# A change to a kernel

A Trainium2 kernel in raw Bass. Each change is traced through the code before it is run; then its result is given, and at the end why.

## The inputs

From the reference program:

~~~python
kernel_name = 'mk_flamingo_gated_d4_seqx_r8_309f21'
~~~

The reference program's inputs, by name, type and shape:

~~~text
x: float32 [2, 512, 128]
ctx_1024: float32 [2, 77, 128]
mask_Bx1xSxS2_if1: int32 [2, 1, 512, 77]
g_xattn: float32 [4]
g_ffn: float32 [4]
L0_xattn_w_sim: float32 [384]
L0_xattn_b_sim: float32 [1]
L0_xattn_W_qv: float32 [512, 128]
L0_xattn_b_qv: float32 [128]
L0_ffn_w1_shared: float32 [128, 512]
L0_ffn_w2_shared: float32 [512, 128]
L0_ffn_w1_routed: float32 [8, 128, 512]
L0_ffn_w2_routed: float32 [8, 512, 128]
L0_ffn_w_router: float32 [128, 8]
L1_xattn_Wq: float32 [128, 1024]
L1_xattn_Wk: float32 [128, 1024]
L1_xattn_Wv: float32 [128, 1024]
L1_xattn_Wo: float32 [1024, 128]
L1_ffn_w1: float32 [512, 128]
L1_ffn_b1: float32 [512]
L1_ffn_w2: float32 [128, 512]
L1_ffn_b2: float32 [128]
L2_xattn_Wq: float32 [128, 128]
L2_xattn_Wk: float32 [128, 128]
L2_xattn_Wv: float32 [128, 128]
L2_xattn_Wo: float32 [128, 128]
L2_xattn_bo: float32 [128]
L2_ffn_w_gate: float32 [512, 128]
L2_ffn_w_up: float32 [512, 128]
L2_ffn_w_down: float32 [128, 512]
L3_xattn_Wq: float32 [128, 128]
L3_xattn_bq: float32 [128]
L3_xattn_Wk: float32 [128, 128]
L3_xattn_bk: float32 [128]
L3_xattn_Wv: float32 [128, 128]
L3_xattn_bv: float32 [128]
L3_ffn_Wr: float32 [128, 8]
L3_ffn_br: float32 [8]
L3_ffn_W1: float32 [8, 128, 512]
L3_ffn_b1: float32 [8, 512]
L3_ffn_W2: float32 [8, 512, 128]
L3_ffn_b2: float32 [8, 128]
~~~

## The kernel

This version passes the check below. Parts that the changes do not touch are left out, as marked.

~~~python
from contextlib import ExitStack
import numpy as np
import concourse.bass as bass
from concourse import mybir
ALU = mybir.AluOpType
ACT = mybir.ActivationFunctionType
F32 = mybir.dt.float32
BF16 = mybir.dt.bfloat16
F32R = mybir.dt.float32r
I32 = mybir.dt.int32
U32 = mybir.dt.uint32
AX = mybir.AxisListType.X
RMAX = bass.bass_isa.ReduceOp.max
RADD = bass.bass_isa.ReduceOp.add
P = 128
B, SEQ, D = 2, 512, 128
TB = SEQ // P
T = B * TB
R = 77
E = 8
FF = 512
C = FF // P
H = 16
HR = H * R
CH = -(-HR // P)
HB = 512 // R
HEADS = [(h, min(h + HB, H)) for h in range(0, H, HB)]
DH1, DH2 = 64, D // H
# ... lines 29 to 42 stand in the diff
    def __init__(self, banks, full, free, keys):
        self.banks, self.full_sems, self.free_sems = banks, full, free
        self.use = {k: (i % len(banks), i // len(banks)) for i, k in enumerate(keys)}
        assert len(self.use) == len(keys)
    def bank(self, key):
        return self.banks[self.use[key][0]]
    def full(self, key):
        return self.full_sems[self.use[key][0]]
    def free(self, key):
        return self.free_sems[self.use[key][0]]
# ... lines 53 to 56 left out
    def filled(self, key):
        return self.full(key), self.use[key][1] + 1
    def freed(self, key):
        return self.free(key), self.use[key][1] + 1
def bank_keys():
    s = ["cb0"]
    o = []
# ... lines 64 to 78 stand in the diff
    s += [("sh", 0, c) for c in range(C)]
    t += [("v2", b, i) for b in range(B) for i in range(len(TCH))]
# ... lines 81 to 88 left out
    for layer in ("L1x", "L2x"):
# ... lines 90 to 108 left out
    t += [("lnT", "L3x", b) for b in range(B)]
    s += [("s3", b) for b in range(B)]
# ... lines 111 to 117 stand in the diff
    return s, t, o
def program(nc, a, out):
    ctx = ExitStack()
    with ctx:
        def sb(name, shape, dt=F32):
            return ctx.enter_context(nc.sbuf_tensor(name, shape, dt))
        def sem(name):
            return ctx.enter_context(nc.semaphore(name))
        x = sb("x", [P, T, D])
        ctx_rows = sb("ctx_rows", [R, B, D])
        ctxT = sb("ctxT", [P, B, R])
        gates = sb("gates", [P, 8])
        simw = sb("simw", [P, 3])
        b_sim = sb("b_sim", [1, 1])
        wqv0 = sb("wqv0", [P, 4, D])
# ... lines 133 to 137 left out
        wqT1 = sb("wqT1", [P, H * DH1 // P, D])
        wkv1 = sb("wkv1", [P, 2, H * DH1])
        wo1 = sb("wo1", [P, H * DH1 // P, D])
# ... lines 141 to 149 left out
        wr3 = sb("wr3", [P, E])
        br3 = sb("br3", [1, E])
        b1_3 = sb("b1_3", [P, E, C])
        ident = sb("ident", [P, P])
        identb = sb("identb", [P, P], BF16)
        ones = sb("ones", [P, P])
        iota8 = sb("iota8", [P, E])
        iotaj = sb("iotaj", [P, NB])
# ... lines 158 to 166 stand in the diff
        n1 = sb("n1", [P, B, CH, D])
# ... lines 168 to 171 left out
        m3 = sb("m3", [P, B * R])
        cb3 = sb("cb3_row", [1, B * R])
# ... lines 174 to 181 left out
        wsc = sb("wsc", [P, 20])
# ... lines 183 to 189 stand in the diff
        att_all = sb("att_all", [P, B * TB * (R + P)])
        att = att_all[:, 0:B * TB * R].rearrange("p (b t r) -> p b t r", b=B, t=TB)
        attT = att_all[0:R, B * TB * R:].rearrange("r (b n) -> r b n", b=B)
# ... lines 193 to 195 left out
        hqT, prodT = hq_prod[:, 0, :, :], hq_prod[:, 1, :, :]
        bat = sb("bat", [P, B, 12])
        wb0 = sb("wb0", [P, B, D])
# ... lines 199 to 210 left out
        pos = sb("pos", [P, K2, T], U32)
        eidf = sb("eidf", [P, NB])
        eid = sb("eid", [P, NB], U32)
        hT = sb("hT", [P, 2, C, TB * P])
        acc = sb("acc", [P, B, TB, D])
# ... lines 216 to 219 left out
        hmax = sb("hmax", [P, B * C + 2])
# ... lines 221 to 227 stand in the diff
        b1s = sb("b1s", [P, B, C])
        pr = sb("pr", [P, 3, HR])
# ... lines 230 to 235 left out
        guT = hqb[:, :, :].rearrange("p c n -> p (c n)").rearrange("p (t c k) -> p t c k", t=T, c=C)
# ... lines 237 to 242 stand in the diff
        w2s = acc[:, :, :, :].rearrange("p b t d -> p b (t d)")
# ... lines 244 to 257 stand in the diff
               hq_prod[:, :, :, :].rearrange("p w b n -> p (w b n)")[:, 0:HR]]
        b2_flat = m1[:, :, :].rearrange("p b n -> p (b n)")[0:1, 0:E * D]
# ... lines 260 to 265 left out
                        [sem(f"{name}{i}_free") for i in range(len(part))], keys)
# ... lines 267 to 275 stand in the diff
            return ld_sem[name], 16 * DMAS[name]
        const_ready = sem("const_ready")
        pool_step = sem("pool_step")
# ... lines 279 to 282 left out
        zero_ready = sem("zero_ready")
        xg_zero = sem("xg_zero")
# ... lines 285 to 300 stand in the diff
        bmax_ready = sem("bmax_ready")
# ... lines 302 to 308 stand in the diff
        p_exp = sem("p_exp")
# ... lines 310 to 322 left out
        x_final = sem("x_final")
# ... lines 324 to 329 stand in the diff
            if n % TB == TB - 1:
                return O.filled((layer, n // TB))
# ... lines 332 to 335 left out
        def _(sp):
            def ld(name, dst, src):
# ... lines 338 to 351 stand in the diff
            ld("l1x", wqT1[:, :, :], a["wqT1"])
            ld("l1x", wo1[:, :, :], a["wo1"])
# ... lines 354 to 357 left out
            ld("l3x", row_bv3[:, :], a["bv3"])
            ld("shared", experts[:, E, 0, :], a["w1_s"])
# ... lines 360 to 366 stand in the diff
            ld("l1f", b2_1[:, :], a["b2_1"].partition_broadcast(P))
            ld("l2f", fw_gu[:, :, :], a["fw_gu"])
# ... lines 369 to 372 left out
            def weights(j):
                if j >= NW:
                    sp.wait_ge(*O.filled(("dn", j - NW)))
                e = sp.value_load(eid[0:1, j:j + 1], min_val=0, max_val=E - 1)
                sp.dma_start(experts[:, j % NW, :, :].rearrange("p w n -> p (w n)"),
# ... lines 378 to 394 stand in the diff
            sp.wait_ge(*O.filled(("L1x", B - 1)))
            ld("l3f", b2_flat, a["b2_3"])
            outr = out.rearrange("b (t p) d -> p (b t) d", p=P)
            for b in range(B):
                sp.wait_ge(x_final, b + 1)
                sp.dma_start(outr[:, b * TB:b * TB + TB, :], x[:, b * TB:b * TB + TB, :]).then_inc(stored, 16)
            sp.wait_ge(stored, 16 * B)
        @block.gpsimd
# ... lines 403 to 422 stand in the diff
            pool.tensor_copy(identb[:, :], ident[:, :]).then_inc(const_ready, 1)
# ... lines 424 to 432 stand in the diff
            def add_bias(layer, bias, gate):
                first = (B + 1) * (layer == "L2x")
# ... lines 435 to 438 left out
                for b in range(B):
                    rows = x[:, b * TB:b * TB + TB, :]
# ... lines 441 to 443 left out
            def weight_totals():
                pool.wait_ge(wstat_ready, 1)
                pool.partition_all_reduce(wall[:, 0:2], wstat[:, 0:2], P, RMAX)
                pool.partition_all_reduce(wall[:, 2:5], wstat[:, 2:5], P, RADD).then_inc(wall_ready, 1)
            def normalise(layer):
                for n in range(T):
                    pool.wait_ge(p_recip, T * (layer == "L2x") + n + 1)
                    v = pr4[n % 4].rearrange("p (h r) -> p h r", h=H)
                    pool.tensor_tensor(v, v, psums[:, n % 4, 1, :].unsqueeze(2).to_broadcast([P, H, R]),
# ... lines 453 to 480 stand in the diff
                act.wait_ge(*ring_.filled(key))
                act.activation(dst, src, ACT.Copy).then_inc(ring_.free(key), 1)
            def copy_chunks(key, dst, c0, c1):
                bank = TR.bank(key)
                act.wait_ge(*TR.filled(key))
# ... lines 486 to 491 left out
                ins.then_inc(TR.free(key), 1)
            def transposed(layer, b):
                copy_out(TR, ("lnT", layer, b), lnTf[:, b * SEQ:b * SEQ + SEQ], TR.bank(("lnT", layer, b))[:, :])
# ... lines 495 to 500 stand in the diff
                for i in range(3):
# ... lines 502 to 507 left out
            for b in range(B):
                act.wait_ge(*S.freed(("sim", b)))
                act.activation(att[:, b, :, :], att[:, b, :, :], ACT.Exp).then_inc(att_exp, 1)
# ... lines 511 to 531 stand in the diff
            act.activation(k3T[:, :], S.bank("k3")[:, 0:B * R], ACT.Identity, bias=b3x[:, 1:2]).then_inc(S.free("k3"), 1)
# ... lines 533 to 566 left out
            def attention(layer, scale):
                base = T * (layer == "L2x")
# ... lines 569 to 623 left out
            for b in range(B):
                act.wait_ge(*S.freed(("s3", b)))
                act.activation(att[:, b, :, :], att[:, b, :, :], ACT.Exp, scale=D ** -0.5).then_inc(att_exp, 1)
# ... lines 627 to 633 stand in the diff
                    key = ("h3", b, c)
                    act.wait_ge(*S.filled(key))
                    act.activation(hT[:, b, c, :], S.bank(key)[:, :], ACT.Relu,
                                   bias=b1s[:, b, c:c + 1]).then_inc(S.free(key), 1)
        @block.tensor
        def _(pe):
            def acquire(ring_, key):
# ... lines 641 to 652 stand in the diff
                bank = acquire(TR, key)[:, :].bitcast(BF16)
                pe.wait_ge(xq_ready, B * (layer == "L2f") + b + 1)
                for t in range(TB):
                    ins = pe.transpose(bank[:, t * P:t * P + P], xqb[:, b * TB + t, :], identb[:, :])
                ins.then_inc(TR.full(key), 1)
# ... lines 658 to 675 left out
            pe.wait_ge(*loaded("wk1"))
# ... lines 677 to 679 left out
            pe.wait_ge(*S.freed("cb0"))
# ... lines 681 to 693 stand in the diff
                    for h in range(h0, h1):
                        p0, c = DH1 * (h // NK1), h % NK1
# ... lines 696 to 701 stand in the diff
                pe.matmul(bank[:, 0:1], ones[:, :], bat[:, b, 2:3], start=True, stop=True)
                for t in range(TB):
# ... lines 704 to 730 stand in the diff
                pe.wait_ge(*S.freed("k3"))
                pe.matmul(bank[:, 0:B * R], w3x[:, 0, :], k3T[:, :], start=True, stop=True)
                pe.matmul(bank[0:1, B * R:2 * B * R], b3x[:, 0:1], k3T[:, :], start=True, stop=True).then_inc(S.full("m3"), 1)
                bank = acquire(S, "v3")
                for b in range(B):
# ... lines 736 to 744 stand in the diff
                    ins = pe.matmul(bank[:, t * E:t * E + E], lnT[:, b * TB + t, :], w_router[:, :], start=True, stop=True)
# ... lines 746 to 751 stand in the diff
            pe.matmul(bank[:, 0:T * E], before[:, :], takenf, start=True, stop=False)
            for i in range(1, T):
                pe.matmul(bank[:, i * E:T * E], onesb[:, :], takenf[:, 0:(T - i) * E], start=False, stop=i == T - 1)
# ... lines 755 to 762 stand in the diff
            pe.matmul(bank[:, B * R:2 * B * R], w2x[:, 2, :], ctxTf, start=True, stop=True).then_inc(S.full("kv2"), 1)
            pe.wait_ge(*loaded("l3x"))
            bank = acquire(S, "k3")
            pe.matmul(bank[:, 0:B * R], w3x[:, 1, :], ctxTf, start=True, stop=True).then_inc(S.full("k3"), 1)
            pe.wait_ge(*S.freed(("n1T", len(HALVES) - 1)))
# ... lines 768 to 785 left out
            def group(g):
# ... lines 787 to 793 stand in the diff
                pe.wait_ge(*TR.freed(("xgT", j // 4)))
                pe.wait_ge(w_loaded[j % NW], 16 * (j // NW + 1))
# ... lines 796 to 943 left out
            for b in range(B):
                transpose_rows("L3x", b)
# ... lines 946 to 955 stand in the diff
                pe.wait_ge(att_ready, B + b + 1)
                for t in range(TB):
                    ins = pe.transpose(bank[0:R, t * P:t * P + P], att[:, b, t, :], ident[:, :])
                ins.then_inc(TR.full(("aT3", b)), 1)
            for b in range(B):
# ... lines 961 to 965 left out
                ins.then_inc(O.full(("L3x", b)), 1)
            for b in range(B):
# ... lines 968 to 982 stand in the diff
                    bank = acquire(S, ("h3", b, c))
                    pe.wait_ge(*lnT_done("L3f", b))
                    pe.matmul(bank[:, :], w1s[:, b, c * P:c * P + P], lnTf[:, b * SEQ:b * SEQ + SEQ],
                              start=True, stop=True).then_inc(S.full(("h3", b, c)), 1)
# ... lines 987 to 998 stand in the diff
            steps = [0]
            def step(ins):
# ... lines 1001 to 1023 stand in the diff
                rows = x[:, b * TB:b * TB + TB, :]
                dve.wait_ge(*O.filled(key))
                dve.scalar_tensor_tensor(rows, O.bank(key)[:, :].rearrange("p (t d) -> p t d", t=TB),
                                         G[:, gate:gate + 1], rows, ALU.mult, ALU.add).then_inc(O.free(key), 1)
# ... lines 1028 to 1035 left out
            dve.tensor_scalar(cb0[:, :], S.bank("cb0")[0:1, 0:B * R], b_sim[:, 0:1], None, ALU.add).then_inc(S.free("cb0"), 1)
# ... lines 1037 to 1067 left out
            for b in range(B):
# ... lines 1069 to 1074 stand in the diff
                                  ALU.mult).then_inc(S.free(("hc", b)), 1)
# ... lines 1076 to 1090 stand in the diff
                dve.wait_ge(*S.filled(key))
                dve.tensor_copy(logits[:, b * TB:b * TB + TB, :],
                                S.bank(key)[:, 0:TB * E].rearrange("p (t e) -> p t e", t=TB)).then_inc(S.free(key), 1)
                dve.wait_ge(*S.freed(key))
# ... lines 1095 to 1156 left out
            def add_shared(b):
                key = ("shy", b)
                rows = x[:, b * TB:b * TB + TB, :]
                dve.wait_ge(*O.filled(key))
                dve.scalar_tensor_tensor(rows, O.bank(key)[:, :].rearrange("p (t d) -> p t d", t=TB), G[:, 4:5], rows,
# ... lines 1162 to 1169 stand in the diff
                                                   ALU.mult, ALU.add)
# ... lines 1171 to 1186 left out
            def attention(layer, finish):
                base = T * (layer == "L2x")
# ... lines 1189 to 1221 left out
            for b in range(B):
                rows = ln[:, b * TB:b * TB + TB, :]
# ... lines 1224 to 1243 left out
            for b in range(B):
                key = ("L1f", b)
                q, rows = qtmp[:, b, :, :], x[:, b * TB:b * TB + TB, :]
# ... lines 1247 to 1306 left out
                softmax_out(b, B + b + 1)
# ... lines 1308 to 1321 stand in the diff
                e = dve.value_load(top3i[0:1, b, 0:1], min_val=0, max_val=E - 1)
                dve.tensor_copy(w1s[:, b, :], ex_flat[:, bass.ds(e * (2 * FF), FF)])
# ... lines 1324 to 1326 left out
            for b in range(B):
                rows, key = x[:, b * TB:b * TB + TB, :], ("L3f", b)
# ... lines 1329 to 1331 left out
def layout(i):
    def rows(w, n):
# ... lines 1334 to 1372 left out
~~~

## The check

Each version is built for the chip and then run in the instruction-level simulator with its race detector on. The run must end, and the outputs must be finite and agree with the reference within bounds. A version can fail by a data race, a semaphore race, a deadlock, NaN or inf, wrong values, a read of memory that it has not written, or a refusal by the build. The simulator fills memory that was never written with NaN and refuses most reads of bytes that still belong to an earlier tile. The race detector takes semaphore waits and drains, with what follows from them, as order. Queue order serves between TensorE's matmuls and transposes, except in the row-tile case below; on another engine it does not order a compute instruction's write after an earlier compute instruction's read, whatever the distance. It also counts as data races, when nothing orders them, two engines on one PSUM bank and 32-partition quadrant, reads included; two matmuls from different row tiles of one tiling mode into one bank and quadrant; and two Pool instructions in which different Q7 cores both read or both write the same 16 partitions, the cores being counted from each operand's start partition. A wait on an engine's compute instruction covers its earlier compute instructions. Most reads of SBUF or PSUM bytes last written under another tensor's name are refused, padding included.

## Change 1, to the kernel above

~~~diff
--- before.py
+++ after.py
@@ -29,14 +29,14 @@
 NK1 = H * DH1 // P
 K2 = 2
 NB = (SEQ * B * K2 + E * (P - 1)) // P
-NW = E
+NW = 5
+W = D + 4
 GRP = [(g, min(g + 4, NB)) for g in range(0, NB, 4)]
 HALVES = [(h, min(h + 3, half + H // 2)) for half in (0, H // 2) for h in range(half, half + H // 2, 3)]
 TCH = [(c, min(c + 4, CH)) for c in range(0, CH, 4)]
 EPS = 1e-5
 MAGIC = 1.5 * 2.0 ** 23
 MASKED = -(2.0 ** 100)
-GUESS = 1593268703.0
 QP = 127.0
 LAYERS = ["L0x", "L0f", "L1x", "L1f", "L2x", "L2f", "L3x", "L3f"]
 class Ring:
@@ -64,15 +64,18 @@
     t = [("lnT", "L0x", b) for b in range(B)]
     s += [("kv1", 0, i) for i in range(3)]
     s += [("sim", b) for b in range(B)]
-    s += [("hc", b) for b in range(B)]
+    s += ["cw1"]
     t += [("aT0", b) for b in range(B)]
     s += [("hq", b) for b in range(B)]
+    s += [("hc", b) for b in range(B)]
     o += [("L0x", b) for b in range(B)]
+    s += [("kv1", 1, i) for i in range(3)]
     t += [("lnT", "L0f", b) for b in range(B)]
-    s += [("router", b) for b in range(B)]
-    s += [("kv1", 1, i) for i in range(3)]
+    s += [("router", 0)]
+    s += [("m1", i) for i in range(len(HALVES) // 2)]
+    s += [("router", 1)]
     s += ["rank"]
-    s += [("m1", i) for i in range(len(HALVES))]
+    s += [("m1", i) for i in range(len(HALVES) // 2, len(HALVES))]
     s += [("n1T", i) for i in range(len(HALVES))]
     s += ["kv2", "k3", "m3", "v3"]
     t += [("n1", b, i) for b in range(B) for i in range(len(TCH))]
@@ -111,7 +114,6 @@
     t += [("aT3", b) for b in range(B)]
     o += [("L3x", b) for b in range(B)]
     t += [("lnT", "L3f", b) for b in range(B)]
-    s += [("mean", b) for b in range(B)]
     s += [("pick", b) for b in range(B)]
     s += [("h3", b, c) for b in range(B) for c in range(C)]
     o += [("L3f", b) for b in range(B)]
@@ -158,9 +160,9 @@
         before = sb("before", [P, P], BF16)
         onesb = sb("onesb", [P, P], BF16)
         headmask = sb("headmask", [P, H])
-        inv_seq = sb("inv_seq", [P, 1])
         magic = sb("magic", [P, 1])
         G = sb("G", [P, 8])
+        minus_half = sb("minus_half", [P, TB])
         m0 = sb("m0", [P, B, R])
         cb0 = sb("cb0_row", [1, B * R])
         m1 = sb("m1", [P, B, HR])
@@ -183,7 +185,7 @@
         bn = sb("bn", [P, T, 6])
         mv = sb("mv", [P, T, 2])
         rstd = sb("rstd", [P, T])
-        newton = sb("newton", [P, B, 3, TB])
+        var = sb("var", [P, B, TB])
         ln = sb("ln", [P, T, D])
         lnT = sb("lnT", [P, T, P])
         lnTf = lnT[:, :, :].rearrange("p t n -> p (t n)")
@@ -221,7 +223,7 @@
         hall = sb("hall", [P, 2])
         tsc = sb("tsc", [P, 8, T])
         gub = sb("gub", [P, 2, FF], BF16)
-        mean3 = sb("mean3", [P, B])
+        sum3 = sb("sum3", [P, B])
         sc3 = sb("sc3", [1, B, 8])
         top3 = sb("top3", [1, B, 8])
         top3i = sb("top3i", [1, B, 8], U32)
@@ -237,6 +239,7 @@
         qtmp = wqT1[:, :, :].rearrange("p (b t) d -> p b t d", b=B)
         b2s = wb0[0:1, :, :]
         mask = att_all[:, 0:B * TB * R].rearrange("p (n r) -> p n r", r=R).bitcast(I32)
+        cw1 = hqT[0:R, 0, 0:B * D].rearrange("r (b d) -> r b d", b=B)
         q2T = hqT
         o2T = hqT
         w1s = prodT
@@ -244,14 +247,17 @@
         ctxTf = ctxT[:, :, :].rearrange("p b r -> p (b r)")
         ex_flat = experts[:, :, :, :].rearrange("p e w n -> p (e w n)")
         b1_flat = b1_3[:, :, :].rearrange("p e c -> p (e c)")
-        xs = pr[:, :, :].rearrange("p n c -> p (n c)")[:, 0:NB * D].rearrange("p (j d) -> p j d", j=NB)
+        xs = ex_flat[:, NW * 2 * FF:NW * 2 * FF + NB * W].rearrange("p (j d) -> p j d", j=NB)
+        back = xs.bitcast(U32)
         prTf = prT[:, :, :, :].rearrange("p n c k -> p (n c k)")
         xgT = prTf[:, 0:2 * 4 * P].rearrange("p (g n) -> p g n", g=2)
         hb = prTf[:, 2 * 4 * P:2 * 4 * P + 3 * C * P].rearrange("p (n c k) -> p n c k", n=3, c=C)
         gy = ex_flat[:, 0:K2 * T * D].rearrange("p (k t d) -> p k t d", k=K2, t=T)
         ysb = acc[:, 0, :, :]
-        zero = acc[:, 1, 0, :]
-        past = acc[:, 1, 1:3, :].rearrange("p a d -> p (a d)")[:, 0:NB * E].rearrange("p (j e) -> p j e", j=NB)
+        lnk = prTf[:, 0:T * W].rearrange("p (t d) -> p t d", t=T)
+        lnk1 = prTf[:, T * W:2 * T * W].rearrange("p (t d) -> p t d", t=T)
+        zero = acc[:, 1, 0:2, :].rearrange("p a d -> p (a d)")[:, 0:W]
+        past = acc[:, 1, 2:4, :].rearrange("p a d -> p (a d)")[:, 0:NB * E].rearrange("p (j e) -> p j e", j=NB)
         nT = pr[:, 1:1 + B, :]
         pr4 = [pr[:, 0, :], pr[:, 1, :], pr[:, 2, :], att_all[:, 0:HR]]
         v2T = [wkv1[:, :, :].rearrange("p w n -> p (w n)")[:, 0:HR],
@@ -267,9 +273,9 @@
         S = ring("S", banks[0:4], s_keys)
         TR = ring("T", banks[4:6], t_keys)
         O = ring("O", banks[6:8], o_keys)
-        xg = nc.dram_tensor("xg", (NB * P, D), F32, kind="Internal").ap()
-        yg = nc.dram_tensor("yg", (NB * P, D), F32, kind="Internal").ap()
-        DMAS = {"x0": 1, "x1": 1, "ctx": 4, "gates": 2, "l0x": 3, "wk1": 1, "l1x": 3, "l2x": 2, "l3x": 3, "mask": 1,
+        xg = nc.dram_tensor("xg", (NB * P, W), F32, kind="Internal").ap()
+        yt = nc.dram_tensor("yt", (1 + K2 * T * P, D), F32, kind="Internal").ap()
+        DMAS = {"x0": 1, "x1": 1, "ctx": 3, "gates": 2, "l0x": 4, "wk1": 1, "l1x": 3, "l2x": 2, "l3x": 3, "mask": 1,
                 "l1f": 4, "l2f": 2, "l3f": 6, "shared": 2}
         ld_sem = {n: sem("loaded_" + n) for n in DMAS}
         def loaded(name):
@@ -285,16 +291,19 @@
         taken_ready = sem("taken_ready")
         pos_ready = sem("pos_ready")
         eid_ready = sem("eid_ready")
-        scattered = sem("scattered")
+        scattered = [sem(f"scattered{i}") for i in range(T // 2)]
         xs_loaded = [sem(f"xs{g}_loaded") for g in range(len(GRP))]
         w_loaded = [sem(f"w{i}_loaded") for i in range(NW)]
         y_stored = [sem(f"y{i}_stored") for i in range(4)]
-        gathered = [sem(f"gathered{t}") for t in range(T)]
+        y_back = [sem(f"y_back{b}") for b in range(B)]
+        rows_copied = sem("rows_copied")
         pen_ready = sem("pen_ready")
         wstat_ready = sem("wstat_ready")
         wall_ready = sem("wall_ready")
         wq_ready = sem("wq_ready")
         ln_ready = sem("ln_ready")
+        var_ready = sem("var_ready")
+        rstd_ready = sem("rstd_ready")
         xq_ready = sem("xq_ready")
         att_exp = sem("att_exp")
         att_ready = sem("att_ready")
@@ -302,7 +311,6 @@
         bmax_all = sem("bmax_all")
         bat_sub = sem("bat_sub")
         bat_exp = sem("bat_exp")
-        prod_ready = sem("prod_ready")
         wb0_ready = sem("wb0_ready")
         gap_ready = sem("gap_ready")
         gap_exp = sem("gap_exp")
@@ -324,6 +332,8 @@
         stored = sem("stored")
         def ln_done(layer, b):
             return ln_ready, 2 * LAYERS.index(layer) + b + 1
+        def var_done(layer, b):
+            return var_ready, 2 * LAYERS.index(layer) + b + 1
         def lnT_done(layer, b):
             return TR.freed(("lnT", layer, b))
         def pT_read(layer, n):
@@ -338,14 +348,10 @@
                 sp.dma_start(dst, src).then_inc(ld_sem[name], 16)
             xr = a["x"].rearrange("b (t p) d -> p (b t) d", p=P)
             ld("x0", x[:, 0:TB, :], xr[:, 0:TB, :])
-            ld("ctx", ctxT[:, :, :], a["ctxT"])
-            ld("ctx", simw[:, :], a["simw"])
             ld("x1", x[:, TB:T, :], xr[:, TB:T, :])
+            ld("l0x", wqv0[:, :, :], a["wqv0"])
             ld("wk1", wkv1[:, 0, :], a["wk1"])
             ld("mask", mask[:, :, :], a["mask"].rearrange("b (t p) r -> p (b t) r", p=P))
-            ld("ctx", ctx_rows[:, :, :], a["ctx_rows"])
-            ld("ctx", b_sim[:, :], a["b_sim"])
-            ld("l0x", wqv0[:, :, :], a["wqv0"])
             ld("l0x", bqv0[:, :], a["bqv0"].partition_broadcast(P))
             ld("l0x", w_router[:, :], a["w_router"])
             ld("l1x", wkv1[:, 1, :], a["wv1"])
@@ -360,7 +366,7 @@
             ld("shared", experts[:, E, 1, :], a["w2_s"])
             sp.wait_ge(zero_ready, 1)
             sp.dma_start(xg.rearrange("(j p) d -> p j d", p=P),
-                         zero.unsqueeze(1).to_broadcast([P, NB, D])).then_inc(xg_zero, 16)
+                         zero.unsqueeze(1).to_broadcast([P, NB, W])).then_inc(xg_zero, 16)
             ld("l1f", fw1[:, :], a["fw1"])
             ld("l1f", fw2[:, :, :], a["fw2"])
             ld("l1f", fb1[:, :], a["fb1"])
@@ -378,17 +384,22 @@
                              a["w12_0"][bass.ds(e * P, P), :]).then_inc(w_loaded[j % NW], 16)
             sp.wait_ge(eid_ready, 1)
             for j in range(NW):
+                if j > 0:
+                    sp.wait_ge(scattered[j - 1], 16 * 2 * K2)
                 weights(j)
-            sp.wait_ge(scattered, 16 * K2 * T)
-            sp.wait_ge(*TR.filled(("n1", B - 1, len(TCH) - 1)))
             for g, (j0, j1) in enumerate(GRP):
                 sp.dma_start(xs[:, j0:j1, :],
                              xg[j0 * P:j1 * P, :].rearrange("(j p) d -> p j d", p=P)).then_inc(xs_loaded[g], 16)
-            for j in range(NB):
-                if j + NW < NB:
-                    weights(j + NW)
-                sp.wait_ge(*O.freed(("dn", j)))
-                sp.dma_start(yg[j * P:j * P + P, :], ysb[:, j % 4, :]).then_inc(y_stored[j % 4], 16)
+            for j in range(NW, NB):
+                weights(j)
+            sp.wait_ge(*O.filled(("dn", NB - 1)))
+            for i in range(4):
+                sp.wait_ge(y_stored[i], 16 * len(range(i, NB, 4)))
+            for b in range(B):
+                for k in range(K2):
+                    r = 1 + k * T * P + b * SEQ
+                    sp.dma_start(gy[:, k, b * TB:b * TB + TB, :],
+                                 yt[r:r + SEQ, :].rearrange("(t p) d -> p t d", p=P)).then_inc(y_back[b], 16)
             sp.wait_ge(*ln_done("L1x", B - 1))
             ld("l3f", experts[:, 0:E, 0, :], a["w1_3"])
             ld("l3f", experts[:, 0:E, 1, :], a["w2_3"])
@@ -403,20 +414,23 @@
         def _(pool):
             pool.dma_start(gates[:, 0:4], a["g_xattn"].partition_broadcast(P)).then_inc(ld_sem["gates"], 16)
             pool.dma_start(gates[:, 4:8], a["g_ffn"].partition_broadcast(P)).then_inc(ld_sem["gates"], 16)
+            pool.memset(minus_half[:, :], -0.5).then_inc(pool_step, 1)
             pool.memset(ident[:, :], 0.0).then_inc(pool_step, 1)
             pool.memset(headmask[:, :], 1.0).then_inc(pool_step, 1)
             pool.memset(ones[:, :], 1.0)
-            pool.memset(inv_seq[:, :], 1.0 / SEQ)
             pool.memset(magic[:, :], MAGIC)
             pool.iota(iota8[:, :], pattern=[[1, E]], base=0, channel_multiplier=0,
                       allow_small_or_imprecise_dtypes=True).then_inc(const_ready, 1)
             pool.memset(zero, 0.0).then_inc(zero_ready, 1)
-            pool.wait_ge(pool_step, 2)
+            for k, rows in enumerate((lnk, lnk1)):
+                pool.iota(rows[:, :, D:W].bitcast(I32), pattern=[[P, T], [0, W - D]], base=1 + k * T * P,
+                          channel_multiplier=1)
+            pool.wait_ge(pool_step, 3)
             pool.affine_select(out=ident[:, :], in_=ident[:, :], compare_op=ALU.not_equal, fill=1.0,
                                base=0, pattern=[[-1, P]], channel_multiplier=1).then_inc(const_ready, 1)
             pool.affine_select(out=headmask[:, :], in_=headmask[:, :], compare_op=ALU.is_ge, fill=0.0,
                                base=0, pattern=[[-DH2, H]], channel_multiplier=1).then_inc(pool_step, 1)
-            pool.wait_ge(pool_step, 3)
+            pool.wait_ge(pool_step, 4)
             pool.affine_select(out=headmask[:, :], in_=headmask[:, :], compare_op=ALU.is_ge, fill=0.0,
                                base=DH2 - 1, pattern=[[DH2, H]], channel_multiplier=-1).then_inc(const_ready, 1)
             pool.wait_ge(const_ready, 2)
@@ -424,9 +438,15 @@
             pool.iota(iotaj[:, :], pattern=[[1, NB]], base=0, channel_multiplier=0,
                       allow_small_or_imprecise_dtypes=True).then_inc(const_ready, 1)
             pool.memset(onesb[:, :], 1.0).then_inc(pool_step, 1)
-            pool.wait_ge(pool_step, 4)
+            pool.wait_ge(pool_step, 5)
             pool.affine_select(out=before[:, :], in_=onesb[:, :], compare_op=ALU.is_ge, fill=0.0,
                                base=-1, pattern=[[1, P]], channel_multiplier=-1).then_inc(const_ready, 1)
+            def inverse_root(layer):
+                for b in range(B):
+                    pool.wait_ge(*var_done(layer, b))
+                    pool.tensor_tensor(rstd[:, b * TB:b * TB + TB], var[:, b, :], minus_half[:, :],
+                                       ALU.pow).then_inc(rstd_ready, 1)
+            inverse_root("L0x")
             for b in range(B):
                 pool.wait_ge(bmax_ready, b + 1)
                 pool.partition_all_reduce(bat[:, b, 1:2], bat[:, b, 0:1], P, RMAX).then_inc(bmax_all, 1)
@@ -453,28 +473,35 @@
                                        ALU.mult).then_inc(p_ready, 1)
             pool.wait_ge(*loaded("l0x"))
             add_bias("L0x", bqv0, 0)
+            inverse_root("L0f")
             pool.wait_ge(xg_zero, 16)
             pool.wait_ge(pos_ready, 1)
+            pool.wait_ge(rows_copied, B)
             for t in range(T):
-                for k in range(K2):
+                for k, rows in enumerate((lnk, lnk1)):
                     pool.indirect_dma_start(out=xg, out_offset=bass.IndirectOffsetOnAxis(ap=pos[:, k, t:t + 1], axis=0),
-                                            in_=ln[:, t, :], in_offset=None).then_inc(scattered, 16)
-            weight_totals()
-            for i in range(4):
-                pool.wait_ge(y_stored[i], 16 * len(range(i, NB, 4)))
-            for t in range(T):
-                for k in range(K2):
-                    pool.indirect_dma_start(out=gy[:, k, t, :], out_offset=None, in_=yg,
-                                            in_offset=bass.IndirectOffsetOnAxis(ap=pos[:, k, t:t + 1], axis=0)
-                                            ).then_inc(gathered[t], 16)
+                                            in_=rows[:, t, :], in_offset=None).then_inc(scattered[t // 2], 16)
+            for j in range(NB):
+                if j % 4 == 0:
+                    pool.wait_ge(xs_loaded[j // 4], 16)
+                pool.wait_ge(*O.freed(("dn", j)))
+                pool.indirect_dma_start(out=yt, out_offset=bass.IndirectOffsetOnAxis(ap=back[:, j, D:D + 1], axis=0),
+                                        in_=ysb[:, j % 4, :], in_offset=None).then_inc(y_stored[j % 4], 16)
+                if j == 6:
+                    weight_totals()
+            inverse_root("L1x")
             normalise("L1x")
+            inverse_root("L1f")
             for i in range(2):
                 pool.wait_ge(amax_ready, i + 1)
                 pool.partition_all_reduce(hall[:, i:i + 1], hmax[:, B * C + i:B * C + i + 1], P,
                                           RMAX).then_inc(amax_all, 1)
             pool.wait_ge(*loaded("l2x"))
+            inverse_root("L2x")
             add_bias("L2x", bo2, 2)
             normalise("L2x")
+            for layer in ("L2f", "L3x", "L3f"):
+                inverse_root(layer)
         @block.scalar
         def _(act):
             def copy_out(ring_, key, dst, src):
@@ -495,6 +522,9 @@
             def quantised(layer, b):
                 copy_out(TR, ("xqT", layer, b), xqT[:, b * SEQ:b * SEQ + SEQ],
                          TR.bank(("xqT", layer, b))[:, :].bitcast(BF16)[:, 0:SEQ])
+            for name, dst, src in (("ctx", ctxT[:, :, :], a["ctxT"]), ("ctx", simw[:, :], a["simw"]),
+                                   ("ctx", b_sim[:, :], a["b_sim"]), ("l0x", ctx_rows[:, :, :], a["ctx_rows"])):
+                act.dma_start(dst, src).then_inc(ld_sem[name], 16)
             act.wait_ge(*loaded("gates"))
             act.activation(G[:, :], gates[:, :], ACT.Tanh).then_inc(gates_ready, 1)
             def keys_values_1(w):
@@ -511,21 +541,28 @@
                 act.wait_ge(bat_sub, b + 1)
                 act.activation(bat[:, b, 8:12], bat[:, b, 8:12], ACT.Exp,
                                accum_out=bat[:, b, 2:3]).then_inc(bat_exp, 1)
-            def copy_heads(name, dst):
-                for i, (h0, h1) in enumerate(HALVES):
+            def copy_heads(name, dst, first, last):
+                for i in range(first, last):
+                    h0, h1 = HALVES[i]
                     copy_out(S, (name, i), dst[:, :, h0 * R:h1 * R].rearrange("p b (h r) -> p h b r", r=R),
                              S.bank((name, i))[:, 0:(h1 - h0) * B * R].rearrange("p (h b r) -> p h b r", b=B, r=R))
+            copy_out(S, "cw1", cw1[:, :, :], S.bank("cw1")[0:R, 0:B * D].rearrange("r (b d) -> r b d", b=B))
             for b in range(B):
                 copy_out(TR, ("aT0", b), attT[:, b, :], TR.bank(("aT0", b))[0:R, :])
-            for b in range(B):
-                copy_out(S, ("hq", b), hqT[:, b, :], S.bank(("hq", b))[:, :])
-            for b in range(B):
-                transposed("L0f", b)
+            def rows_again(b):
+                act.wait_ge(*ln_done("L0f", b))
+                act.activation(lnk1[:, b * TB:b * TB + TB, 0:D], lnk[:, b * TB:b * TB + TB, 0:D],
+                               ACT.Copy).then_inc(rows_copied, 1)
             keys_values_1(1)
+            transposed("L0f", 0)
+            rows_again(0)
+            copy_heads("m1", m1, 0, len(HALVES) // 2)
+            transposed("L0f", 1)
+            rows_again(1)
             act.wait_ge(gap_ready, 1)
             act.activation(tw[:, 1, :], tw[:, 0, :], ACT.Exp).then_inc(gap_exp, 1)
-            copy_heads("m1", m1)
-            copy_heads("n1T", nT)
+            copy_heads("m1", m1, len(HALVES) // 2, len(HALVES))
+            copy_heads("n1T", nT, 0, len(HALVES))
             copy_out(S, "kv2", kv2T[:, :, :], S.bank("kv2")[:, 0:2 * B * R].rearrange("p (w r) -> p w r", w=2))
             act.wait_ge(*loaded("l3x"))
             act.wait_ge(*S.filled("k3"))
@@ -627,7 +664,10 @@
             for b in range(B):
                 copy_out(TR, ("aT3", b), attT[:, b, :], TR.bank(("aT3", b))[0:R, :])
             for b in range(B):
-                transposed("L3f", b)
+                key = ("lnT", "L3f", b)
+                act.wait_ge(*TR.filled(key))
+                act.activation(lnTf[:, b * SEQ:b * SEQ + SEQ], TR.bank(key)[:, :], ACT.Copy,
+                               accum_out=sum3[:, b:b + 1]).then_inc(TR.free(key), 1)
             for b in range(B):
                 act.wait_ge(pick_ready, b + 1)
                 for c in range(C):
@@ -641,12 +681,12 @@
                 if ring_.reused(key):
                     pe.wait_ge(*ring_.freed_before(key))
                 return ring_.bank(key)
-            def transpose_rows(layer, b):
+            def transpose_rows(layer, b, rows=ln):
                 key = ("lnT", layer, b)
                 bank = acquire(TR, key)
                 pe.wait_ge(*ln_done(layer, b))
                 for t in range(TB):
-                    ins = pe.transpose(bank[:, t * P:t * P + P], ln[:, b * TB + t, :], ident[:, :])
+                    ins = pe.transpose(bank[:, t * P:t * P + P], rows[:, b * TB + t, 0:D], ident[:, :])
                 ins.then_inc(TR.full(key), 1)
             def transpose_quantised(layer, b):
                 key = ("xqT", layer, b)
@@ -681,13 +721,15 @@
             for b in range(B):
                 bank = acquire(S, ("sim", b))
                 pe.wait_ge(*lnT_done("L0x", b))
-                for t in range(TB):
-                    o = bank[:, t * R:t * R + R]
-                    pe.matmul(o, lnT[:, b * TB + t, :], m0[:, b, :], start=True, stop=False)
-                    ins = pe.matmul(o, ones[0:1, :], cb0[:, b * R:b * R + R], start=False, stop=True)
+                pe.matmul(bank[:, 0:TB * R].rearrange("p (t r) -> p t r", t=TB), ones[0:1, :],
+                          cb0[:, b * R:b * R + R].unsqueeze(1).to_broadcast([1, TB, R]), start=True, stop=False)
+                for t in range(TB):
+                    ins = pe.matmul(bank[:, t * R:t * R + R], lnT[:, b * TB + t, :], m0[:, b, :],
+                                    start=False, stop=t == TB - 1)
                 ins.then_inc(S.full(("sim", b)), 1)
-            def per_head(name, w, weight):
-                for i, (h0, h1) in enumerate(HALVES):
+            def per_head(name, w, weight, first, last):
+                for i in range(first, last):
+                    h0, h1 = HALVES[i]
                     key = (name, i)
                     bank = acquire(S, key)
                     pe.wait_ge(*S.freed(("kv1", w, 2)))
@@ -696,6 +738,21 @@
                         ins = pe.matmul(bank[:, (h - h0) * B * R:(h - h0 + 1) * B * R], weight[p0:p0 + DH1, c, :],
                                         kv1T[p0:p0 + DH1, w, c, :], start=True, stop=True)
                     ins.then_inc(S.full(key), 1)
+            pe.wait_ge(*loaded("l0x"))
+            bank = acquire(S, "cw1")
+            for b in range(B):
+                ins = pe.matmul(bank[0:R, b * D:b * D + D], ctxT[:, b, :], wqv0[:, 1, :], start=True, stop=True)
+            ins.then_inc(S.full("cw1"), 1)
+            for b in range(B):
+                bank = acquire(TR, ("aT0", b))
+                pe.wait_ge(att_ready, b + 1)
+                for t in range(TB):
+                    ins = pe.transpose(bank[0:R, t * P:t * P + P], att[:, b, t, :], ident[:, :])
+                ins.then_inc(TR.full(("aT0", b)), 1)
+            for b in range(B):
+                bank = acquire(S, ("hq", b))
+                pe.wait_ge(*TR.freed(("aT0", b)))
+                pe.matmul(bank[:, :], ctx_rows[:, b, :], attT[:, b, :], start=True, stop=True).then_inc(S.full(("hq", b)), 1)
             for b in range(B):
                 bank = acquire(S, ("hc", b))
                 pe.wait_ge(bat_exp, b + 1)
@@ -704,27 +761,19 @@
                     ins = pe.matmul(bank[:, 1:2], ln[:, b * TB + t, :], bat[:, b, 8 + t:9 + t],
                                     start=(t == 0), stop=(t == TB - 1))
                 ins.then_inc(S.full(("hc", b)), 1)
-            for b in range(B):
-                bank = acquire(TR, ("aT0", b))
-                pe.wait_ge(att_ready, b + 1)
-                for t in range(TB):
-                    ins = pe.transpose(bank[0:R, t * P:t * P + P], att[:, b, t, :], ident[:, :])
-                ins.then_inc(TR.full(("aT0", b)), 1)
-            for b in range(B):
-                bank = acquire(S, ("hq", b))
-                pe.wait_ge(*TR.freed(("aT0", b)))
-                pe.matmul(bank[:, :], ctx_rows[:, b, :], attT[:, b, :], start=True, stop=True).then_inc(S.full(("hq", b)), 1)
-            pe.wait_ge(*loaded("l0x"))
+            pe.wait_ge(*S.freed("cw1"))
             for b in range(B):
                 bank = acquire(O, ("L0x", b))
+                for t in range(TB):
+                    pe.matmul(bank[:, t * D:t * D + D], attT[:, b, t * P:t * P + P], cw1[:, b, :],
+                              start=(t == 0), stop=False)
                 pe.wait_ge(wb0_ready, b + 1)
+                for t in range(TB):
+                    pe.matmul(bank[:, t * D:t * D + D], lnT[:, b * TB + t, :], wb0[:, b, :], start=False, stop=False)
                 pe.wait_ge(*S.freed(("hq", b)))
-                pe.wait_ge(prod_ready, b + 1)
-                for t in range(TB):
-                    o = bank[:, t * D:t * D + D]
-                    pe.matmul(o, lnT[:, b * TB + t, :], wb0[:, b, :], start=True, stop=False)
-                    pe.matmul(o, hqT[:, b, t * P:t * P + P], wqv0[:, 1, :], start=False, stop=False)
-                    ins = pe.matmul(o, prodT[:, b, t * P:t * P + P], wqv0[:, 2, :], start=False, stop=True)
+                for t in range(TB):
+                    ins = pe.matmul(bank[:, t * D:t * D + D], prodT[:, b, t * P:t * P + P], wqv0[:, 2, :],
+                                    start=False, stop=t == TB - 1)
                 ins.then_inc(O.full(("L0x", b)), 1)
             def m3_and_v3():
                 bank = acquire(S, "m3")
@@ -736,9 +785,7 @@
                     pe.matmul(bank[0:R, b * D:b * D + D], ctxT[:, b, :], w3x[:, 2, :], start=True, stop=False)
                     ins = pe.matmul(bank[0:R, b * D:b * D + D], ones[0:1, 0:R], row_bv3[:, :], start=False, stop=True)
                 ins.then_inc(S.full("v3"), 1)
-            for b in range(B):
-                transpose_rows("L0f", b)
-            for b in range(B):
+            def router(b):
                 bank = acquire(S, ("router", b))
                 pe.wait_ge(*lnT_done("L0f", b))
                 for t in range(TB):
@@ -746,6 +793,11 @@
                 ins.then_inc(S.full(("router", b)), 1)
             pe.wait_ge(*loaded("l1x"))
             keys_values_1(1)
+            transpose_rows("L0f", 0, lnk)
+            router(0)
+            per_head("m1", 0, wqT1, 0, len(HALVES) // 2)
+            transpose_rows("L0f", 1, lnk)
+            router(1)
             bank = acquire(S, "rank")
             takenf = taken[:, :, :].rearrange("p t e -> p (t e)")
             pe.wait_ge(taken_ready, 1)
@@ -755,8 +807,8 @@
             for t in range(T):
                 ins = pe.matmul(bank[:, T * E:T * E + E], onesb[:, :], taken[:, t, :], start=(t == 0), stop=(t == T - 1))
             ins.then_inc(S.full("rank"), 1)
-            per_head("m1", 0, wqT1)
-            per_head("n1T", 1, wo1)
+            per_head("m1", 0, wqT1, len(HALVES) // 2, len(HALVES))
+            per_head("n1T", 1, wo1, 0, len(HALVES))
             pe.wait_ge(*loaded("l2x"))
             bank = acquire(S, "kv2")
             pe.matmul(bank[:, 0:B * R], w2x[:, 1, :], ctxTf, start=True, stop=True)
@@ -787,7 +839,7 @@
                 bank = acquire(TR, ("xgT", g))
                 pe.wait_ge(xs_loaded[g], 16)
                 for j in range(*GRP[g]):
-                    ins = pe.transpose(bank[:, (j % 4) * P:(j % 4 + 1) * P], xs[:, j, :], ident[:, :])
+                    ins = pe.transpose(bank[:, (j % 4) * P:(j % 4 + 1) * P], xs[:, j, 0:D], ident[:, :])
                 ins.then_inc(TR.full(("xgT", g)), 1)
             def block_up(j):
                 bank = acquire(S, ("bu", j))
@@ -946,10 +998,11 @@
             for b in range(B):
                 bank = acquire(S, ("s3", b))
                 pe.wait_ge(*lnT_done("L3x", b))
-                for t in range(TB):
-                    o = bank[:, t * R:t * R + R]
-                    pe.matmul(o, lnT[:, b * TB + t, :], m3[:, b * R:b * R + R], start=True, stop=False)
-                    ins = pe.matmul(o, ones[0:1, :], cb3[:, b * R:b * R + R], start=False, stop=True)
+                pe.matmul(bank[:, 0:TB * R].rearrange("p (t r) -> p t r", t=TB), ones[0:1, :],
+                          cb3[:, b * R:b * R + R].unsqueeze(1).to_broadcast([1, TB, R]), start=True, stop=False)
+                for t in range(TB):
+                    ins = pe.matmul(bank[:, t * R:t * R + R], lnT[:, b * TB + t, :], m3[:, b * R:b * R + R],
+                                    start=False, stop=t == TB - 1)
                 ins.then_inc(S.full(("s3", b)), 1)
             for b in range(B):
                 bank = acquire(TR, ("aT3", b))
@@ -968,15 +1021,9 @@
                 transpose_rows("L3f", b)
             pe.wait_ge(*loaded("l3f"))
             for b in range(B):
-                bank = acquire(S, ("mean", b))
-                for t in range(TB):
-                    ins = pe.matmul(bank[:, 0:1], ln[:, b * TB + t, :], inv_seq[:, :],
-                                    start=(t == 0), stop=(t == TB - 1))
-                ins.then_inc(S.full(("mean", b)), 1)
-            for b in range(B):
                 bank = acquire(S, ("pick", b))
-                pe.wait_ge(*S.freed(("mean", b)))
-                pe.matmul(bank[0:1, 0:E], mean3[:, b:b + 1], wr3[:, :], start=True, stop=True).then_inc(S.full(("pick", b)), 1)
+                pe.wait_ge(*lnT_done("L3f", b))
+                pe.matmul(bank[0:1, 0:E], sum3[:, b:b + 1], wr3[:, :], start=True, stop=True).then_inc(S.full(("pick", b)), 1)
             for b in range(B):
                 pe.wait_ge(pick_ready, b + 1)
                 for c in range(C):
@@ -987,12 +1034,12 @@
             for b in range(B):
                 bank = acquire(O, ("L3f", b))
                 pe.wait_ge(*S.freed(("h3", b, C - 1)))
-                for t in range(TB):
-                    o = bank[:, t * D:t * D + D]
+                pe.matmul(bank[:, :].rearrange("p (t d) -> p t d", t=TB), ones[0:1, :],
+                          b2s[:, b, :].unsqueeze(1).to_broadcast([1, TB, D]), start=True, stop=False)
+                for t in range(TB):
                     for c in range(C):
-                        pe.matmul(o, hT[:, b, c, t * P:t * P + P], w2s[:, b, c * P:c * P + P],
-                                  start=(c == 0), stop=False)
-                    ins = pe.matmul(o, ones[0:1, :], b2s[:, b, :], start=False, stop=True)
+                        ins = pe.matmul(bank[:, t * D:t * D + D], hT[:, b, c, t * P:t * P + P], w2s[:, b, c * P:c * P + P],
+                                        start=False, stop=t == TB - 1 and c == C - 1)
                 ins.then_inc(O.full(("L3f", b)), 1)
         @block.vector
         def _(dve):
@@ -1001,23 +1048,17 @@
                 steps[0] += 1
                 ins.then_inc(dve_step, 1)
                 dve.wait_ge(dve_step, steps[0])
-            def normalise(layer, b, ready=True):
+            def normalise(layer, b, out=ln):
                 for t in range(b * TB, b * TB + TB):
                     ins = dve.bn_stats(bn[:, t, :], x[:, t, :])
                 step(ins)
                 for t in range(b * TB, b * TB + TB):
                     ins = dve.bn_aggr(mv[:, t, :], bn[:, t, :])
                 step(ins)
-                y, sq = rstd[:, b * TB:b * TB + TB], newton[:, b, 2, :]
-                dve.tensor_scalar(newton[:, b, 1, :], mv[:, b * TB:b * TB + TB, 1], EPS, -0.5, ALU.add, ALU.mult)
-                step(dve.tensor_scalar(newton[:, b, 0, :], mv[:, b * TB:b * TB + TB, 1], EPS, 0.5, ALU.add, ALU.mult))
-                step(dve.tensor_scalar(y.bitcast(I32), newton[:, b, 0, :].bitcast(I32), -0.5, GUESS, ALU.mult, ALU.add))
-                for _ in range(3):
-                    step(dve.tensor_tensor(sq, y, y, ALU.mult))
-                    step(dve.tensor_tensor(sq, sq, newton[:, b, 1, :], ALU.mult))
-                    step(dve.scalar_tensor_tensor(y, sq, 1.5, y, ALU.add, ALU.mult))
+                dve.tensor_scalar(var[:, b, :], mv[:, b * TB:b * TB + TB, 1], EPS, None, ALU.add).then_inc(var_ready, 1)
+                dve.wait_ge(rstd_ready, var_done(layer, b)[1])
                 for t in range(b * TB, b * TB + TB):
-                    ins = dve.tensor_scalar(ln[:, t, :], x[:, t, :], mv[:, t, 0:1], rstd[:, t:t + 1],
+                    ins = dve.tensor_scalar(out[:, t, 0:D], x[:, t, :], mv[:, t, 0:1], rstd[:, t:t + 1],
                                             ALU.subtract, ALU.mult)
                 ins.then_inc(ln_ready, 1)
             def update(key, b, gate, src=None):
@@ -1069,6 +1110,11 @@
                 softmax_out(b, b + 1)
             dve.wait_ge(*loaded("l0x"))
             for b in range(B):
+                key = ("hq", b)
+                dve.wait_ge(*S.filled(key))
+                dve.tensor_tensor(prodT[:, b, :], S.bank(key)[:, :], lnTf[:, b * SEQ:b * SEQ + SEQ],
+                                  ALU.mult).then_inc(S.free(key), 1)
+            for b in range(B):
                 dve.wait_ge(*S.filled(("hc", b)))
                 step(dve.reciprocal(bat[:, b, 3:4], S.bank(("hc", b))[:, 0:1]))
                 dve.tensor_scalar(bat[:, b, 4:5], S.bank(("hc", b))[:, 1:2], bat[:, b, 3:4], None,
@@ -1076,15 +1122,11 @@
                 dve.wait_ge(*S.freed(("hc", b)))
                 dve.scalar_tensor_tensor(wb0[:, b, :], wqv0[:, 3, :], bat[:, b, 4:5], wqv0[:, 0, :], ALU.mult,
                                          ALU.add).then_inc(wb0_ready, 1)
-            for b in range(B):
-                dve.wait_ge(*S.freed(("hq", b)))
-                dve.tensor_tensor(prodT[:, b, :], hqT[:, b, :], lnTf[:, b * SEQ:b * SEQ + SEQ],
-                                  ALU.mult).then_inc(prod_ready, 1)
             dve.wait_ge(gates_ready, 1)
             for b in range(B):
                 dve.wait_ge(biased, b + 2)
                 update(("L0x", b), b, 0)
-                normalise("L0f", b)
+                normalise("L0f", b, lnk)
             dve.wait_ge(const_ready, 6)
             for b in range(B):
                 key = ("router", b)
@@ -1162,8 +1204,8 @@
                                          ALU.mult, ALU.add).then_inc(O.free(key), 1)
                 dve.wait_ge(*O.freed(key))
             def combine(b):
+                dve.wait_ge(y_back[b], 16 * K2)
                 for t in range(b * TB, b * TB + TB):
-                    dve.wait_ge(gathered[t], 16 * K2)
                     step(dve.scalar_tensor_tensor(x[:, t, :], gy[:, 0, t, :], pw[:, 0, t:t + 1], x[:, t, :],
                                                   ALU.mult, ALU.add))
                     ins = dve.scalar_tensor_tensor(x[:, t, :], gy[:, 1, t, :], pw[:, 1, t:t + 1], x[:, t, :],
@@ -1308,14 +1350,12 @@
             for b in range(B):
                 update(("L3x", b), b, 3)
                 normalise("L3f", b)
-            for b in range(B):
-                dve.wait_ge(*S.filled(("mean", b)))
-                dve.tensor_copy(mean3[:, b:b + 1], S.bank(("mean", b))[:, 0:1]).then_inc(S.free(("mean", b)), 1)
             dve.wait_ge(*loaded("l3f"))
             for b in range(B):
                 key = ("pick", b)
                 dve.wait_ge(*S.filled(key))
-                dve.tensor_tensor(sc3[:, b, :], S.bank(key)[0:1, 0:E], br3[:, :], ALU.add).then_inc(S.free(key), 1)
+                dve.scalar_tensor_tensor(sc3[:, b, :], S.bank(key)[0:1, 0:E], 1.0 / SEQ, br3[:, :], ALU.mult,
+                                         ALU.add).then_inc(S.free(key), 1)
                 dve.wait_ge(*S.freed(key))
                 step(dve.max(top3[:, b, :], sc3[:, b, :]))
                 step(dve.max_index(top3i[:, b, :], top3[:, b, :], sc3[:, b, :]))
~~~

### Trace

1. Hunks in order.
- `NW` goes 8 to 5, `W`=132, `GUESS` is dropped.
- S keys are reordered: `cw1` added, `hc` moved, routers and `m1` interleaved, `mean` dropped.
- Constants: `minus_half` in, `inv_seq` out. `newton` becomes `var`, `mean3` becomes `sum3`.
- Aliases: `cw1` in `hqT`; `xs`/`back` in `experts`; `lnk`/`lnk1` in `prT`; `zero` resized, `past` moved.
- DRAM: `xg` is W wide, `yt` replaces `yg`. `DMAS`: `ctx` 3, `l0x` 4.
- Semaphores `scattered[4]`, `y_back`, `rows_copied`, `var_ready`, `rstd_ready` arrive; `prod_ready` and `gathered` go.
- SP, Pool, ACT, PE and DVE streams follow these.

2. Sizes. NB = (2048+1016)//128 = 23. `xs` starts at 5*1024 = 5120 and spans 23*132 = 3036, ending at 8156, below the shared expert at 8192. Weight slots 0..4 end at 5120. `gy` is 2048 wide, slots 0 and 1. `zero` takes 132 of 256 and `past` 184 of the next 256. `lnk` is 0..1056 and `lnk1` 1056..2112, inside the 2560 that `xgT` and `hb` already use.

3. Index columns. `pool.iota(rows[:, :, D:W].bitcast(I32)...)` gives 1+k*1024+128t+p, reaching 2048; `yt` has 2049 rows. The iotas carry no increment, so is the scatter's read of them ordered? The second headmask `affine_select` comes later on Pool and raises `pool_step` to 4; `pool.wait_ge(pool_step, 4)` covers them. The recount is minus_half 1, ident 2, headmask 3, select 4, onesb 5; the waits 3, 4, 5 agree.

4. Rows. DVE writes `lnk` columns 0:D and increments `ln_ready`. ACT waits `ln_done("L0f", b)`, copies to `lnk1`, and increments `rows_copied`. Pool waits for B=2 before scattering, so both sources are complete.

5. Scatter counts. t=0,1 give four DMAs on `scattered[0]`, 64 in all; t=6,7 give the same on `scattered[3]`. SP waits `16 * 2 * K2` = 64 for j=1..4, so all four semaphores reach their full sum before the first `xs` load. The removed `TR.filled(("n1",...))` wait guarded `xs` inside `pr`, which `xs` has left.

6. Does `xgT` overwrite `lnk` while a scatter reads it? ACT's copy needs `xgT` filled, which needs `xs_loaded[g]`, which SP issues after every scatter. `hb` follows later still. PE's reads of `lnk` and ACT's `rows_again` read precede the same chain.

7. Weights. `weights(5)` waits `O.filled(("dn", 0))` and reuses slot 0; `weights(22)` waits dn 17, slot 2. PE waits `16 * (j // NW + 1)`: 16, then 32, up to 80 for j=20..22. SP no longer waits on O.freed; Pool does, before each store.

8. Return path. Pool at j waits `xs_loaded[j//4]` and `O.freed(("dn", j))`. SP later waits `y_stored[i]` at 96, 96, 96, 80 for 23 blocks, then loads `gy` from r=1, 513, 1025, 1537. Each `y_back[b]` receives 32, and DVE waits 32. Every row read was written, because each (token, k) owns one slot. `gy` overlies slots 0 and 1 only after dn 22 is filled.

9. Padding rows of `xg` are zero, so their index is 0 and they hit `yt` row 0. The Trainium skill says repeated scatter indices leave one writer's data; row 0 is never read. Two neighbouring scatters can be in flight and both hit row 0, since Pool does not wait `y_stored[j-1]`. Whether the detector works on exact rows here is not shown. The earlier scatters into `xg` were also unordered, but on distinct rows. This suspicion stays partly open.

10. `weight_totals()` at j==6 waits `wstat_ready`. Its producer's place in the DVE stream is left out. A place behind dn 11 or so would lock through the four `ysb` slots; the printed lines show no such thing.

11. `inverse_root`. DVE increments `var_ready` 2*layer+b+1 and waits the same number of `rstd_ready`; Pool serves L0x to L3f in order. For L0f, `add_bias` finishes both batches first, and DVE needs only `biased` b+2. L2x is served before the L2x bias. `var` is rewritten only after `rstd_ready`; `rstd` is rewritten after a later DVE increment that covers the earlier reads. No PSUM operand reaches Pool. The Trainium skill does not say whether `pow` is accepted there; all values are positive, variance plus 1e-5.

12. S ring. PE acquires sim, cw1, hq, hc, kv1(1), router 0, m1 0..2, router 1, rank, m1 3..5, n1T: the key order exactly. Router 1 reuses router 0's bank, freed by DVE after both L0f normalises, neither needing router 1. Rank reuses m1_0, which ACT frees before `gap_ready`. m1_5 reuses router 1. There is no cycle.

13. L0x sums. `cw1` is [77,256] at partition 0; (att·ctx)·Wq equals att·cw1. The start at t==0 clears the bank's bits, so t=1..3 overwrite on first touch, then `wb0` and `prodT` terms add. `prodT` now comes from PSUM on DVE; `S.freed(("hq", b))` is its completion. DVE's read of `lnTf` is covered through PE's earlier `lnT_done`.

14. Rank-one openings of `sim`, `s3`, `L3f`: N = 308, 308, 512, all at most one bank, M = 128. The start clears the bits and sets those columns, and the following matmuls add.

15. `sum3` is the token sum per feature by `accum_out`; PE waits `lnT_done("L3f", b)`. DVE multiplies by 1/SEQ and adds `br3`, with one PSUM input. This matches the mean.

16. Loads. `ctx` is ctxT, simw, b_sim = 3. `l0x` is wqv0, bqv0, w_router, ctx_rows = 4, with the full 64 awaited. `ctx_rows` is read after PE's `l0x` wait. The `l3f` load over `xs` follows `ln_done("L1x", 1)`, hence after all stores.

17. Weighing. No certain fault was found. The riskiest access is the overlapping store to `yt` row 0, harmless to the result because `r = 1 + ...` skips it, yet a possible race report. Second is the hidden place of `wstat_ready`. The forecast is a pass, with a data race the main alternative.

Verdict before the run: it passes the check (chance of passing: 66 in 100).

### Result

The version failed with a data race.

~~~text
RaceCondition: Single-core race (core 0)
WRITE(yt) without proper synchronization with prior op WRITE(yt) that updates y2_stored to 16, but this WRITE only waited on y2_stored >= 0. Both are SDMA packets (numbered per (queue, engine) ring, over the whole run, in the order their producers registered them): prior is packets on SWDGE queue 0 (qPoolDynamic) engines 0,1,2,3,4,5,6,7,8,9,10,11,12,13,14,15 (#20 on engine 0); current is packets on SWDGE queue 0 (qPoolDynamic) engines 11,12,13,14,15 (#22 on engine 0): the two DMAs spray these bytes over their engines differently (or the simulator does not know which engine moves which byte of  [cut]
Prior Instruction I-605 :  PL DMACopy out=[dt.float32@yt_set:[[128, 2049], [1, 128]]] in=[dt.float32@acc_set+256:[[1024, 128], [1, 128]], dt.uint32@experts_set+5512:[[9216, 128], [1, 1]], R[Pool_last_index_603]] queue=qPoolDynamic mode=Copy oob_is_err=True cce_op=AluOpType.bypass single_packet=False ant_dge_precooked=False  update:S[y2_stored]+=16
Current Instruction I-614 :  PL DMACopy out=[dt.float32@yt_set:[[128, 2049], [1, 128]]] in=[dt.float32@acc_set:[[1024, 128], [1, 128]], dt.uint32@experts_set+5776:[[9216, 128], [1, 1]], R[Pool_last_index_612]] queue=qPoolDynamic mode=Copy oob_is_err=True cce_op=AluOpType.bypass single_packet=False ant_dge_precooked=False  update:S[y0_stored]+=16
~~~

## Trying a fix

Step 9 names it. Offsets 5512 and 5776 in `experts_set` are the index columns of j=2 and j=4, on `y2_stored` and `y0_stored`; both padded blocks write `yt` row 0. The message's tail is cut. Each store must wait for the previous one's full count.

~~~diff
--- before.py
+++ after.py
@@ -486,4 +486,6 @@
                     pool.wait_ge(xs_loaded[j // 4], 16)
                 pool.wait_ge(*O.freed(("dn", j)))
+                if j > 0:
+                    pool.wait_ge(y_stored[(j - 1) % 4], 16 * ((j - 1) // 4 + 1))
                 pool.indirect_dma_start(out=yt, out_offset=bass.IndirectOffsetOnAxis(ap=back[:, j, D:D + 1], axis=0),
                                         in_=ysb[:, j % 4, :], in_offset=None).then_inc(y_stored[j % 4], 16)
~~~

Store j now follows the completion of store j-1, and so of all earlier ones, which orders every write of row 0. The next increment of the awaited semaphore comes from store j+3, issued after the wait, so the counts stay safe and no cycle appears. Repeated indices inside one store remain; the message does not complain of them. A later fault in the left-out lines, hidden until now, is the main risk. Chance of passing: 80 in 100.

The patched version passed the check.

The pass confirms that ordering the stores ends the reported race; the patched version was not run on a chip. The patch cures it and gives up overlap between successive stores, padded or not. "Each store must wait" is too strong: separate destinations for padding rows, set in the index columns first filled into `xg`, are another place to mend. "orders every write of row 0" is false inside one store, where indices repeat. That blocks 2 and 4 were padded is inferred.

## Why change 1 failed

The deciding rule is the check's: unordered writes to the same DRAM bytes are a race, and the Trainium skill's DMA page agrees that a shared queue does not order two DMAs. Before the change SP stored each block to its own rows of `yg`, `j * P` to `j * P + P`, so padding rows had places of their own and no two stores overlapped.

On a chip nothing fixes which store's row lands last in row 0, but the `gy` loads begin at `r = 1 + ...` and never read it. Only the checker objects.

The trace in hindsight. Step 9 found the mechanism but left it "partly open", and step 17 ranked it below a pass because row 0 is "harmless to the result". The check does not ask whether raced bytes are read.

Counting settles it. Of 23*128 = 2944 rows 2048 hold a token for one of its two experts, and the 896 padding rows, at most 128 per block, occupy at least 7 of 23 blocks. Even if reuse of the four `ysb` slots orders stores four or more apart, 7 blocks spaced so would need 25. Some two padded blocks therefore lie within three of each other, with no printed wait on the earlier store. Step 9 also named only neighbouring stores; the reported ones are two apart.

Step 3 misnamed an instruction: the first `headmask` `affine_select` raises `pool_step` to 4, while the second raises `const_ready`. Its conclusion stands.

Step 10's `wstat_ready` doubt was not the failure: the patched version leaves that wait alone and passes.

To carry over. When scatters send padding rows to one dummy destination row, ask whether two scatters with no wait between them can both hit it. Under this check that is a data race even if the row is never read, and one Pool queue does not order the DMAs.
